# A change to a kernel

A Trainium2 kernel in Tile. Each change is traced through the code before it is run; then its result is given, and at the end why.

## The inputs

From the reference program:

~~~python
kernel_name = 'mk_cond_resid_d1_seqx_r2_26c2ff'
_drawn_inputs = setup_inputs
def setup_inputs(seed: int=0):
    np.random.seed(seed)
    _w = jnp.asarray
    def _rec_inputs():
        import jax
        import jax.numpy as jnp
        _rk = jax.random.key(seed)
        x = -0.000125 + 0.9999 * jax.random.normal(jax.random.fold_in(_rk, 1), (32, 512, 512), jnp.float32)
        _lenS = 512 - jax.random.randint(jax.random.fold_in(_rk, 7), (32,), 0, max(1, 512 // 4) + 1, jnp.int32)
        _lenS2 = 512 - jax.random.randint(jax.random.fold_in(_rk, 8), (32,), 0, max(1, 512 // 4) + 1, jnp.int32)
        cond_1024 = -0.00493535 + 1.00056 * jax.random.normal(jax.random.fold_in(_rk, 11), (32, 512), jnp.float32)
        return (x, cond_1024)
    x, cond_1024 = _rec_inputs()
    def _L0_cond_setup():
        import jax, jax.numpy as jnp
        import numpy as np
        import math
        N, T, D, H = (64, 256, 512, 512)
        def lstm_forward(x, h0, Wx, Wh, b):
            Hd = h0.shape[1]
            xW = jnp.einsum('ntd,dg->ntg', x, Wx) + b
            c0 = jnp.zeros_like(h0)
            def step(carry, xw_t):
                prev_h, prev_c = carry
                a = xw_t + prev_h @ Wh
                i = jax.nn.sigmoid(a[:, :Hd])
                f = jax.nn.sigmoid(a[:, Hd:2 * Hd])
                o = jax.nn.sigmoid(a[:, 2 * Hd:3 * Hd])
                g = jnp.tanh(a[:, 3 * Hd:])
                next_c = f * prev_c + i * g
                next_h = o * jnp.tanh(next_c)
                return ((next_h, next_c), next_h)
            (_, _), hs = jax.lax.scan(step, (h0, c0), jnp.swapaxes(xW, 0, 1))
            return jnp.swapaxes(hs, 0, 1)
        key = jax.random.key(seed)
        k1, k2, k3, k4 = jax.random.split(key, 4)
        x = jax.random.normal(k1, (N, T, D), dtype=jnp.float32)
        h0 = jax.random.normal(k2, (N, H), dtype=jnp.float32)
        Wx = jax.random.normal(k3, (D, 4 * H), dtype=jnp.float32) / math.sqrt(D)
        Wh = jax.random.normal(k4, (H, 4 * H), dtype=jnp.float32) / math.sqrt(H)
        b = jnp.zeros((4 * H,), dtype=jnp.float32)
        return {'x': x, 'h0': h0, 'Wx': Wx, 'Wh': Wh, 'b': b}
    _L0_cond_all = _L0_cond_setup()
    _L0_cond_in = {k: v for k, v in _L0_cond_all.items() if k in ('Wx', 'Wh', 'b')}
    del _L0_cond_all
    return {'x': x, 'cond_1024': cond_1024, 'L0_cond_Wx': _L0_cond_in['Wx'], 'L0_cond_Wh': _L0_cond_in['Wh'], 'L0_cond_b': _L0_cond_in['b']}
def setup_inputs(seed=0):
    import zlib
    import numpy as np
    out = dict(_drawn_inputs(seed))
    spreads = {'L0_cond_b': (0.0, 0.1)}
    factors = {}
    for name, (base, spread) in spreads.items():
        noise = np.random.default_rng([zlib.crc32(name.encode()), seed]).standard_normal(out[name].shape)
        drawn = base * np.exp(spread * noise) if base else spread * noise
        out[name] = jnp.asarray(drawn.astype(out[name].dtype))
    for name, factor in factors.items():
        out[name] = (out[name] * factor).astype(out[name].dtype)
    return out
~~~

## The kernel

This version passes the check below. Parts that the changes do not touch are left out, as marked.

~~~python
from bisect import insort
from contextlib import ExitStack
from itertools import count as count_from
import concourse.bass as bass
import concourse.tile as tile
from concourse import mybir
from concourse._compat import with_exitstack
F32 = mybir.dt.float32
AF = mybir.ActivationFunctionType
PSUM = bass.MemoryType.PSUM
DRAM = bass.MemoryType.DRAM
P = 128
B = 32
T = 512
NJ = 4
G = 4
IFG = 3 * P
ROW = 8
NROWS = T // ROW
C = 256
MO = 4
A_OPS = [('add', 2, 3), ('add', 1, 8), ('add', 0, 9), ('add', 6, 7), ('sub', 11, 0), ('sub', 6, 4), ('sub', 13, 2), ('sub', 12, 1), ('add', 1, 3), ('add', 13, 16), ('add', 5, 8), ('add', 3, 5), ('add', 4, 18), ('sub', 6, 0), ('sub', 4, 11), ('add', 5, 22), ('add', 19, 21), ('sub', 7, 19)]
A_OF = [0, 8, 0, 1, 9, 10, 11, 1, 12, 14, 15, 17, 16, 5, 13, 18, 2, 19, 20, 4, 21, 22, 23, 24, 25, 7]
B_OF = [[(2, 1), (3, 1)], [(6, 1)], [(3, 1), (0, -1)], [(4, 1), (6, 1)], [(0, 1), (6, 1)], [(0, 1)], [(1, 1), (3, 1)], [(4, 1), (7, -1)], [(1, 1), (3, 1), (4, 1), (6, 1), (5, -1), (7, -1)], [(3, 1), (0, -1)], [(4, 1), (6, 1), (5, -1), (7, -1)], [(0, 1), (7, -1)], [(4, 1), (0, -1)], [(5, 1)], [(3, 1), (7, -1)], [(1, 1), (6, 1), (2, -1)], [(2, 1), (6, -1)], [(1, 1), (6, 1), (2, -1), (5, -1)], [(2, 1), (1, -1)], [(1, 1)], [(0, 1), (2, 1), (5, 1), (7, 1), (1, -1), (3, -1), (4, -1), (6, -1)], [(1, 1), (3, 1), (7, -1)], [(7, 1)], [(1, 1), (4, 1), (6, 1), (2, -1), (5, -1), (7, -1)], [(4, 1), (7, -1)], [(5, 1), (7, 1), (1, -1), (3, -1)]]
C_OPS = [('sub', 4, 1), ('sub', 26, 3), ('sub', 26, 5), ('sub', 2, 28), ('sub', 3, 28), ('sub', 0, 29), ('sub', 29, 7), ('sub', 6, 32), ('add', 3, 32), ('sub', 33, 8), ('add', 8, 0), ('sub', 9, 27), ('add', 35, 10), ('sub', 11, 7), ('add', 37, 39), ('add', 27, 12), ('add', 39, 12), ('sub', 14, 40), ('sub', 13, 15), ('sub', 1, 15), ('sub', 16, 44), ('add', 1, 16), ('sub', 46, 17), ('sub', 45, 18), ('add', 13, 19), ('sub', 19, 49), ('sub', 20, 2), ('sub', 52, 42), ('sub', 21, 19), ('add', 6, 54), ('add', 14, 55), ('add', 14, 54), ('add', 53, 22), ('add', 55, 22), ('sub', 23, 17), ('add', 56, 60), ('add', 58, 61), ('add', 24, 61), ('add', 52, 63), ('sub', 63, 36), ('sub', 25, 57), ('sub', 25, 65)]
C_OF = [30, 38, 31, 34, 41, 48, 47, 43, 62, 50, 51, 59, 64, 66, 67, 56]
R = len(A_OF)
PAIR_A_OPS = [('add', 0, 1), ('add', 2, 3), ('add', 0, 3), ('sub', 1, 3), ('sub', 2, 0), ('sub', 5, 0), ('sub', 1, 9)]
PAIR_A_OF = [4, 5, 0, 1, 0, 3, 6, 7, 8, 8, 9, 3, 5, 10]
PAIR_B = [22, 5, 19, 13, 14, 12, 11, 24, 2, 16, 26, 17, 18, 1]
PAIR_C_OPS = [('add', 2, 3), ('add', 0, 4), ('add', 1, 4), ('add', 1, 5), ('add', 0, 5), ('add', 18, 6), ('sub', 16, 6), ('add', 19, 7), ('add', 20, 8), ('add', 2, 10), ('add', 23, 9), ('sub', 24, 11), ('add', 23, 12), ('add', 24, 12), ('add', 26, 13)]
PAIR_C_OF = [21, 14, 28, 15, 17, 25, 27, 22]
B_OF.append([(1, 1), (6, 1), (2, -1)])
PER = ROW * MO
HEAD = 6 * ROW
TAIL = 2 * ROW
NSB = (T - HEAD - TAIL) // PER
END = HEAD + NSB * PER
assert END + TAIL == T
LEAD = 25
NODES = 10
FIXED = 160
ROOM = 4300
FIRST_SUMS = 1200
BETWEEN = 1300
HEAD_ROOM = 5000
FILL_ROOM = 3000
HALF_ROOM = 2000
SPACING = 5
LATE_ORDER = (1, 0, 2, 3, (0, (0, 1)), (0, (2, 3)))
COPIED = (23, 24, 25)
SLACK = [2, 2, 2, 8]
PAIR_SLACK = [2, 6]
AHEAD = 5
RAW_FIRST = 4
def rows_by_use():
    found = []
    def visit(v):
        if v < 2 * MO:
            found.append(v // 2)
        else:
            visit(A_OPS[v - 2 * MO][1])
            visit(A_OPS[v - 2 * MO][2])
    for v in A_OF:
        visit(v)
    return list(dict.fromkeys(found))
ROWS_AT = rows_by_use()
PAIR_ROW = 2
UNITS = (
    [(0, 0), (1, 0)]
    + [(0, j) for j in range(1, NJ)]
    + [(1, j) for j in range(1, NJ)]
    + [(i, j) for i in range(2, PAIR_ROW) for j in range(NJ)]
)
EARLY = 2
RESIDENT = (0, 1, 5)
B_AT = [B_OF.index(b) for b in B_OF]
B_OPS = [
# ... lines 79 to 111 left out
    -26,
    (3, "add", 4, 6),
    -4,
    (4, "add", 0, 6),
    -5,
    (0, "add", 2, 3),
    -1,
]
def check_sums():
    value = {b: {b: 1} for b in range(8)}
    for op in B_OPS:
        if isinstance(op, int):
            continue
        n, how, a, b = op
        total = dict(value[a])
        for block, sign in value[b].items():
            total[block] = total.get(block, 0) + (sign if how == "add" else -sign)
        value[8 + n] = {block: sign for block, sign in total.items() if sign}
    for n, terms in enumerate(B_OF):
        assert len(terms) == 1 or value[8 + B_AT[n]] == dict(terms)
check_sums()
PAIR_AT = len(UNITS)
PAIRS = len(PAIR_A_OF)
SECOND_AT = PAIR_AT + PAIRS
OFF = 16
START_STEP = HEAD - LEAD
START = START_STEP + OFF
UNIT_AT = list(range(len(UNITS)))
def second_begin(n):
    return n + n * (START - SECOND_AT - PAIRS) // PAIRS
def begin(n):
    half, at = divmod(n, R // 2)
    return PER // 2 * half + at + (at >= 5) + (at >= 9)
def streamed(n):
    return len(B_OF[n]) > 1 or B_OF[n][0][0] not in RESIDENT
LAST = START + PER * (NSB - 1) + begin(R - 1)
HALVES = LAST + 3 - OFF
LOAD_AT = (2, 14, 15)
EARLY_SUMS = (
    (12, 2, 5, None, "sub", 4, 0),
    (16, 4, 6, 0, "sub", 2, 6),
    (7, 5, 6.5, 2, "sub", 4, 7),
    (2, 5, 7, 3, "sub", 3, 0),
    (15, 6, 7.5, 1, "sub", 1, 8),
    (17, 7, 8.5, 3, "sub", 9, 5),
    (18, 7, 9, 2, "sub", 2, 1),
    (14, 8, 9.5, None, "sub", 3, 7),
    (11, 8, 10, None, "sub", 0, 7),
)
LATE_SUMS = (
    (0, 16, 18, "add", 2, 3, True),
    (4, 19, 20, "add", 0, 6, True),
    (3, 22, 23, "add", 4, 6, True),
    (10, 25, 26, "sub", 8, 5, False),
    (10, 25, 27, "sub", 8, 7, True),
    (8, 29, 30, "add", 8, 1, False),
    (8, 29, 31, "add", 8, 3, True),
    (6, 33, 34, "add", 1, 3, True),
    (21, 36, 37, "sub", 8, 7, True),
    (25, 39, 40, "sub", 5, 8, True),
    (23, 44, 45, "sub", 8, 2, False),
    (23, 44, 46, "add", 8, 1, True),
    (20, 48, 49, "sub", 0, 8, False),
    (20, 48, 50, "sub", 8, 3, True),
)
RELOADS = ((42, 10),)
SINGLES = ((23, 22, 7), (24, 1, 6))
RELEASES = ((26, 4), (27, 6), (40, 7), (51, 2), (51, 3))
ROWS_IN = (0, 1, 2, 10)
DIRECT = (14, 12, 11)
EARLY_SINGLES = (1, 22)
XW_AT = 11
LATE_ROW = END // ROW
LATE_END = END + ROW + 4
LATE_AT = [LAST + 2 + SPACING * u for u in range(NJ + 2)]
LATE_PLAN = (
    ((1, 0), (1, 1), (5, 0)),
    ((5, 1), (6, 0), (6, 1)),
    ((7, 0), (7, 1)),
    ((2, 0), (2, 1), (3, 0)),
    ((3, 1), (4, 0), (4, 1)),
)
FILL_FROM, FILL_TO = LAST + 4, T - 3 + OFF
class Scheme:
    def __init__(self, mo, a_ops, a_of, b_of, c_ops, c_of, begin, late5, copied, slack):
        self.mo, self.a_ops, self.a_of, self.b_of, self.c_ops, self.c_of = mo, a_ops, a_of, b_of, c_ops, c_of
        self.begin, self.late5 = begin, late5
        r = self.r = len(a_of)
        self.node_uses = [a_of.count(v) for v in range(2 * mo + len(a_ops))]
        for _, a, b in a_ops:
            self.node_uses[a] += 1
            self.node_uses[b] += 1
        ready = list(range(r))
        for _, a, b in c_ops:
            ready.append(max(ready[a], ready[b]))
        self.by_ready = {n: [r + i for i in range(len(c_ops)) if ready[r + i] == n] for n in range(r)}
        uses = self.uses = [0] * len(ready)
        self.copied = set()
        for i, (_, a, b) in enumerate(c_ops):
            n = ready[r + i]
            uses[a] += 1
            uses[b] += 1
            for v, other in ((a, b), (b, a)):
                if v < r and (v != n or other == v or n in copied):
                    self.copied.add(v)
        for v in c_of:
            uses[v] += 1
            if v < r:
                self.copied.add(v)
        users = {v: [r + i for i, (_, a, b) in enumerate(c_ops) if v in (a, b)] for v in range(len(ready))}
        at_half = self.at_half = set()
        for v in range(len(ready) - 1, r - 1, -1):
            n = ready[v]
            if (n in c_ops[v - r][1:] and n not in copied) or any(ready[u] == n and u in at_half for u in users[v]):
                at_half.add(v)
        def done_at(n):
            return begin(n) + 4
        limit = self.limit = {}
        for v in range(len(ready) - 1, r - 1, -1):
            n = ready[v]
            limit[v] = min(
                [limit[u] if u not in at_half else done_at(ready[u]) for u in users[v]]
                + [done_at(n) + 1 + slack[at // NJ] for at, u in enumerate(c_of) if u == v]
            )
            if v not in at_half and limit[v] < done_at(n) + 2:
                at_half.add(v)
class Run:
    def __init__(self, scheme, at, row):
        self.scheme, self.at, self.row = scheme, at, row
CYCLE = Scheme(
    MO, A_OPS, A_OF, list(range(R)), C_OPS, C_OF, begin, lambda n: n % (R // 2) in (4, 8, 12), COPIED, SLACK
)
FIRST_PAIR, SECOND_PAIR = (
    Scheme(2, PAIR_A_OPS, PAIR_A_OF, PAIR_B, PAIR_C_OPS, PAIR_C_OF, begin, lambda n: False, (), slack)
    for begin, slack in ((lambda n: n, [2, 2]), (second_begin, PAIR_SLACK))
)
RUNS = [Run(FIRST_PAIR, PAIR_AT, PAIR_ROW), Run(SECOND_PAIR, SECOND_AT, PAIR_ROW + 2)] + [
    Run(CYCLE, START + PER * sb, HEAD // ROW + MO * sb) for sb in range(NSB)
]
AT_FIRST = ((4, (4,)), (3, (2, 3)), (2, (7,)), (0, (1,)), (1, (6,)), (0, (5,)))
IN_STEPS = ((4, (4,)), (2, (7,)), (0, (1,)), (1, (6,)), (0, (5,)), (1, (5,)), (3, (2, 3)))
# ... lines 253 to 264 left out
):
    nc = tc.nc
    const = ctx.enter_context(tc.tile_pool(name="const", bufs=1))
    xpool = ctx.enter_context(tc.tile_pool(name="xpool", bufs=7))
    spool = ctx.enter_context(tc.tile_pool(name="spool", bufs=4))
    rpool = ctx.enter_context(tc.tile_pool(name="rpool", bufs=1))
    upool = ctx.enter_context(tc.tile_pool(name="upool", bufs=1))
    opool = ctx.enter_context(tc.tile_pool(name="opool", bufs=2))
    work = ctx.enter_context(tc.tile_pool(name="work", bufs=1))
    dram = ctx.enter_context(tc.tile_pool(name="dram", bufs=1, space=DRAM))
    psum = ctx.enter_context(tc.tile_pool(name="psum", bufs=1, space=PSUM))
    gates = [psum.tile([P, G * P], F32, name=f"gates_{i}") for i in range(2)]
    accs = [psum.tile([P, 2, C], F32, name=f"acc_{i}") for i in range(2)]
    p5 = psum.tile([P, 2, C], F32, name="p5")
    pps = [psum.tile([P, 2, C], F32, name=f"pp_{i}") for i in range(3)]
    bias_t = const.tile([P, G * NJ], F32, name="bias_t")
    bias_sb = const.tile([P, G * P], F32, name="bias_sb")
    h_init = const.tile([P, NJ, B], F32, name="h_init")
    wh_sb = const.tile([P, NJ, NJ, 2 * C], F32, name="wh_sb")
    raw_sb = const.tile([P, 8, 4, C], F32, name="raw_sb")
    raw = [raw_sb[:, i] for i in range(8)]
    tt_sb = const.tile([P, 8, 4, C], F32, name="tt_sb")
    tt_ = [tt_sb[:, i] for i in range(8)]
    rows, xw, stored = {}, {}, {}
    def load_row(i, a=0, b=ROW, queue=nc.sync):
        if i not in rows:
            rows[i] = xpool.tile([P, ROW, NJ, B], F32, name=f"row_{i}", tag="row")
        queue.dma_start(
            out=rows[i][:, a:b].rearrange("p t q b -> p (t q b)"),
            in_=x[i][:, a * P : b * P],
        )
    xr = {}
    def load_residual(t):
        m = xr[t] = xr[t + 1] = opool.tile([P, 2, NJ, B], F32, name=f"xr_{t}", tag="xr")
        i, a = divmod(t, ROW)
        nc.sync.dma_start(
            out=m.rearrange("p t q b -> p (t q b)"),
            in_=x[i][:, a * P : (a + 2) * P],
        )
    load_row(0, 0, 4, nc.scalar)
    load_row(0, 4, 8, nc.scalar)
    c_init = work.tile([P, P], F32, name="c_init", tag="c", bufs=2)
# ... lines 307 to 321 left out
    def t_pair(j):
        w, t = raw_sb[:, j::NJ], tt_sb[:, j::NJ]
        return [
            lambda: nc.vector.tensor_sub(t[:, :, 0::3], w[:, :, 1::2], w[:, :, 0:2]),
            lambda: nc.vector.tensor_sub(t[:, :, 1], w[:, :, 3], t[:, :, 0]),
            lambda: nc.vector.tensor_sub(t[:, :, 2], w[:, :, 2], t[:, :, 1]),
        ]
    def t_sums(i):
        w, t = raw[i], tt_[i]
        return [
            lambda: nc.vector.tensor_sub(t[:, 0::3], w[:, 1::2], w[:, 0:2]),
            lambda: nc.vector.tensor_sub(t[:, 1], w[:, 3], t[:, 0]),
            lambda: nc.vector.tensor_sub(t[:, 2], w[:, 2], t[:, 1]),
        ]
    def raw_factor(i, s):
        return raw[i][:, {1: 0, 2: 2, 3: 3}[s]] if s in (1, 2, 3) else tt_[i][:, {4: 2, 5: 0, 6: 1, 7: 3}[s]]
    PLACE = {1: (0, 0), 5: (0, 1), 6: (0, 2), 4: (1, 0), 7: (1, 1), 2: (1, 2), 3: (1, 3)}
    kept = {
        n: (
            dram.tile([P, 3 * C], F32, name=f"keep_a_{n}"),
            dram.tile([P, 4 * C], F32, name=f"keep_b_{n}"),
        )
        for n in range(len(B_OF))
        if streamed(n) and B_AT[n] == n
    }
    def keep(n, parts):
        a, b = kept[n]
        if len(parts) == 2:
            nc.sync.dma_start(out=a, in_=parts[0].rearrange("p n c -> p (n c)"))
            nc.sync.dma_start(out=b, in_=parts[1].rearrange("p n c -> p (n c)"))
            return
        a, b = (t.rearrange("p (n c) -> p n c", c=C) for t in kept[n])
        for to, part in zip((a[:, 0:1], a[:, 1:3], b[:, 0:2], b[:, 2:4]), parts):
            nc.sync.dma_start(out=to, in_=part)
    def parts_of(i):
        return raw[i][:, 0:1], tt_[i][:, 0:2], tt_[i][:, 2:4], raw[i][:, 2:4]
    def ring(n, name):
        return (
            rpool.tile([P, 3, C], F32, name=f"wa_{name}", tag="wa", bufs=3),
            rpool.tile([P, 4, C], F32, name=f"wb_{name}", tag="wb", bufs=4),
        )
    def views(t):
        a, b = t
        return (a[:, 0:1], a[:, 1:3]) + ((b[:, 0:2], b[:, 2:4]) if b is not None else ())
    def sources(u):
        return parts_of(u) if isinstance(u, int) else u if len(u) == 4 else views(u)
    def combine(engine, to, how, a, b, parts):
        for part in parts:
            fn = engine.tensor_add if how == "add" else engine.tensor_sub
            fn(sources(to)[part], sources(a)[part], sources(b)[part])
    state = {}
    A_PART, B_PART, WHOLE = (0, 1), (2, 3), (0, 1, 2, 3)
    scratch = []
    def scratch_tile(i):
        return xpool.tile([P, ROW, NJ, B], F32, name=f"scratch_{i}", tag="row").rearrange("p t q b -> p (t q b)")
    def scratch_set(a, b):
        return a.rearrange("p (n c) -> p n c", c=C)[:, 0:3], b.rearrange("p (n c) -> p n c", c=C)
    late, stored_sums = [], set()
    def keep_now(n, t):
        keep(n, sources(t) if isinstance(t, int) else t)
        stored_sums.update((n, half) for half in range(2))
    def make(n, at, by, to, how, a, b, keeps=True):
        done = []
        def part(k):
            t = to()
            combine(nc.vector, t, how, a() if callable(a) else a, b() if callable(b) else b, (k,))
            done.append(k)
            if keeps and len(t) == 4:
                dst = kept[n][k // 2].rearrange("p (n c) -> p n c", c=C)
                nc.sync.dma_start(out=dst[:, ((0, 1), (1, 3), (0, 2), (2, 4))[k][0] : ((0, 1), (1, 3), (0, 2), (2, 4))[k][1]], in_=t[k])
            elif keeps and k % 2:
                nc.sync.dma_start(out=kept[n][k // 2], in_=t[k // 2].rearrange("p n c -> p (n c)"))
            if keeps and k % 2:
                stored_sums.add((n, k // 2))
        for k in range(4):
            push(
                by + k / 8,
                (1 if k == 0 else 2) * C,
                lambda k=k: part(k),
                lambda _, k=k: state["window"] >= at and len(done) == k,
            )
    def in_ring(n):
        job = jobs[PAIR_AT + PAIR_B.index(n)]
        def to():
            if not hasattr(job, "ring"):
                job.ring = ring(None, f"make_{n}")
            return job.ring
        return to
    S = [lambda i=i: scratch[i] for i in range(5)]
    def reload(n, t):
        for to, k in zip(t, kept[n]):
            nc.sync.dma_start(out=to.rearrange("p n c -> p (n c)"), in_=k)
    def head(v):
        state["window"] = v
        if v == 2:
            tiles = []
            for i in range(2):
                k = PAIR_ROW + 1 + i
                rows[k] = xpool.tile([P, ROW, NJ, B], F32, name=f"row_{k}", tag="row")
                tiles.append(scratch_tile(i))
            unit_free.append(rows[PAIR_ROW + 2].rearrange("p (h t) q b -> p h (t q b)", h=2))
            scratch.extend(ring(None, name) for name in ("early_0", "early_1"))
            in_ring(12)()
            extra.append(tiles[0].rearrange("p (h c) -> p h c", h=2))
            scratch.append(scratch_set(tiles[1], tiles[0]))
            spread = [upool.tile([P, 2, C], F32, name=f"early_{i}", tag="xw", bufs=4) for i in range(4)]
            scratch.append((spread[0][:, 0:1], *spread[1:]))
            late.append(tiles[1])
            for args in EARLY_SUMS:
                n, at, by, to, how, a, b = args
                make(n, at, by, S[to] if isinstance(to, int) else in_ring(n), how, *(u if u < 8 else S[u - 8] for u in (a, b)))
        if v == PAIR_AT + 4:
            pair_free.extend(
                spool.tile([P, 2, 2 * C], F32, name=f"slot_h{i}", tag="sums", bufs=2) for i in range(2)
            )
        if v == PAIR_AT + 5:
            pair_free.extend(t for t in unit_free if any(t is u for u in spare + pair_slots))
            pair_free.append(extra[0])
        if v == OFF:
            scratch.append(scratch_set(late[0], scratch_tile(2)))
            for n, at, by, how, a, b, keeps in LATE_SUMS:
                make(n, at, by, S[4], how, *(u if u < 8 else S[4] for u in (a, b)), keeps)
        for at, n in RELOADS:
            if v == at:
                reload(n, scratch[4])
        for at, n, i in SINGLES:
            if v == at:
                keep_now(n, i)
        for at, i in RELEASES:
            if v == at:
                free.extend(as_slot(t[i]) for t in (raw, tt_))
        if v == SECOND_AT + 8:
            assert len(pair_free) == 6
            pair_free[:] = [t for t in pair_free if t is not extra[0]]
            for t in pair_free:
                if any(t is u for u in pair_slots):
                    node_free.extend(pair[:, e] for pair, u in zip(node_pairs[3:], pair_slots) if u is t for e in range(2))
                else:
                    free.append(t)
            pair_free.clear()
    def inner_sums(a, s):
        v = nc.vector
        return [s[:, g] for g in range(4)], [
            lambda: v.tensor_add(s[:, 0], a(1, 0), a(1, 1)),
            lambda: v.tensor_sub(s[:, 1], s[:, 0], a(0, 0)),
            lambda: v.tensor_sub(s[:, 2], a(0, 0), a(1, 0)),
            lambda: v.tensor_sub(s[:, 3], a(0, 1), s[:, 1]),
        ]
    def block(src):
        return lambda g, e: src[:, 4 * g : 4 * g + 4, e]
    def raw_block(i, k):
        return rows[i][:, :, 2 * k : 2 * k + 2]
    due, order = [], count_from(0)
    def push(window, columns, fn, ready):
        insort(due, (window, next(order), columns, fn, ready))
    def run_due(v, room):
        i = spent = 0
        while i < len(due):
            window, _, columns, fn, ready = due[i]
            if window > v and (columns + FIXED > room - spent or not ready(v)):
                i += 1
                continue
            assert ready(window)
            due.pop(i)
            fn()
            spent += columns + FIXED
            i = 0
        return spent
    nodes, node_uses = {}, {}
    node_pairs = [const.tile([P, 2, ROW, 2, B], F32, name=f"nodes_{i}") for i in range(NODES // 2)]
    node_free = [pair[:, e] for pair in node_pairs[:3] for e in range(2)]
    def node(sb, v):
        if v < 2 * sb.scheme.mo:
            return raw_block(sb.row + v // 2, v % 2)
        return nodes[sb, v]
    def node_done(sb, v):
        if v < 2 * sb.scheme.mo:
            return
        node_uses[sb, v] -= 1
        if node_uses[sb, v] == 0:
            node_free.append(nodes.pop((sb, v)))
    def push_sums(job, sb, n):
        mo, a_ops, a_of = sb.scheme.mo, sb.scheme.a_ops, sb.scheme.a_of
        def want(v):
# ... lines 506 to 511 left out
            def make():
                dst = nodes[sb, v] = node_free.pop(0)
                fn = nc.vector.tensor_add if how == "add" else nc.vector.tensor_sub
                fn(dst, node(sb, a), node(sb, b))
                node_done(sb, a)
                node_done(sb, b)
            push(
                job.w,
                4 * P,
                make,
                lambda _: len(node_free) > 0 and all(u < 2 * mo or (sb, u) in nodes for u in (a, b)),
            )
        want(a_of[n])
        s = job.sums = [None] * 4
        def push_sum(i, fn):
            def go():
                s[i] = spool.tile([P, 4, B], F32, name=f"s{i}_{sb.at}_{n}", tag=f"s{i}", bufs=(4, 6, 4, 4)[i])
                fn(nc.vector, block(node(sb, a_of[n])))
            push(
                job.w + i,
                P,
                go,
                lambda v: v + 1 >= job.w + i
                and (a_of[n] < 2 * mo or (sb, a_of[n]) in nodes)
                and (i % 2 == 0 or s[i // 2] is not None),
            )
        push_sum(0, lambda v, a: v.tensor_add(s[0], a(1, 0), a(1, 1)))
# ... lines 539 to 541 left out
    def left(a, s, sums):
        if s in (1, 2, 4):
            return a(*{1: (0, 0), 2: (0, 1), 4: (1, 1)}[s])
        return sums[{5: 0, 6: 1, 7: 2, 3: 3}[s]]
    jobs = {}
    count = 0
    def new_job(w, late5=False):
        nonlocal count
        job = Job()
        job.w, job.w5 = w, w + late5
        job.acc = accs[w % 2][:, w // 2 % 2]
        job.pp = pps[2 * count % 3], pps[(2 * count + 1) % 3]
        count += 1
        jobs[w] = job
        return job
    def product(job, s, part=None):
        early = job.w < EARLY
        first = gates[job.w].rearrange("p (n c) -> p n c", c=C) if early else job.pp[0]
# ... lines 560 to 568 left out
        for m, (a, w) in enumerate(job.factors(s)):
            if part not in (None, m):
                continue
            for t in range(4):
# ... lines 573 to 580 left out
    def products(v):
        for late, ss in AT_FIRST if v < OFF else IN_STEPS:
            job = jobs.get(v - late)
            for s in ss if job and job.w < LATE_AT[0] else ():
                if job.w < EARLY and s not in (4, 7):
# ... lines 586 to 588 left out
                if s == 4:
                    job.release()
        for late, parts in enumerate(LATE_PLAN):
            job = jobs.get(v - late)
            for s, part in parts if job and job.w >= LATE_AT[0] else ():
                product(job, s, part)
# ... lines 595 to 608 left out
    def evacuate_at_first(v):
        finish_halves(v)
        second_sum(v)
        third_sum(v)
        job = jobs.get(v - 1)
        if job and job.w >= EARLY:
            copy_first(job)
            copy_fifth(job)
    def finish_halves(v):
        taken = 0
        for half, late in ((1, 5), (0, 4)):
            job = jobs.get(v - late)
            if job:
                taken += job.finish(half)
        return taken
    def second_sum(v):
        job = jobs.get(v - 2)
        if not job or job.w < EARLY:
            return 0
        nc.vector.tensor_add(job.pu[:, 1], job.acc, job.p5)
        return C + FIXED
    def third_sum(v):
        job = jobs.get(v - 3)
        if not job:
            return 0
        if job.w >= EARLY:
            nc.scalar.copy(job.pp[0], job.pu)
        nc.scalar.copy(job.pp[1][:, 0], job.acc)
        nc.vector.tensor_add(job.pp[1][:, 1], job.acc, job.p5)
        return C + FIXED
    def copy_first(job):
        job.pu = upool.tile([P, 2, C], F32, name=f"pu_{job.w}", tag="pu", bufs=4)
        nc.scalar.copy(job.pu[:, 0], job.acc)
    def copy_fifth(job):
        job.p5 = upool.tile([P, C], F32, name=f"p5_{job.w}", tag="p5", bufs=4)
        nc.scalar.copy(job.p5, p5[:, job.w if job.w < EARLY else 0])
    spare = [const.tile([P, 2, 2 * C], F32, name="slot")]
# ... lines 646 to 651 left out
    def as_slot(t):
        return t.rearrange("p (h n) c -> p h (n c)", h=2)
    def store(i, j, f):
        if i not in stored:
            stored[i] = dram.tile([ROW, P, 2 * C], F32, name=f"xw_{i}", tag="xw", bufs=8)
        to = stored[i].rearrange("(g t) p c -> t p g c", g=2)
        for t in range(4):
            nc.sync.dma_start(out=to[t, j * B : (j + 1) * B], in_=f[t * B : (t + 1) * B])
    def store_half(i, h, js, f):
        if i not in stored:
            stored[i] = dram.tile([ROW, P, 2 * C], F32, name=f"xw_{i}", tag="xw", bufs=8)
        to = stored[i].rearrange("(u g t) p c -> u t p g c", u=2, g=2)
        for at, j in enumerate(js):
            for t in range(2):
                lo = (2 * at + t) * B
                nc.sync.dma_start(out=to[h, t, j * B : (j + 1) * B], in_=f[lo : lo + B])
    def half_block(src, h):
        return lambda g, e: src[:, 4 * h + 2 * g : 4 * h + 2 * g + 2, e]
    def half_factors(i, h, js, made):
        return lambda s: [
            (left(half_block(raw_block(i, k), h), s, made[k]), [raw_factor(NJ * k + j, s) for j in js])
            for k in range(2)
        ]
    def finish_unit(job, i, j, pool=unit_free):
        def finish(half):
# ... lines 677 to 683 left out
            if half:
                if isinstance(j, tuple):
                    store_half(i, *j, job.f)
                else:
                    store(i, j, job.f)
                pool.append(job.f)
            return 0
        return finish
    sums, left_uses, moved = {}, {}, set()
    def last_use(sb, v):
        c = sb.scheme
        return [u for u in (c.c_ops[v - c.r][1:] if v >= c.r else ()) if left_uses.get((sb, u)) == 1 and u not in c.c_of]
    def slot(sb, v):
        ends = last_use(sb, v)
        if ends:
            sums[sb, v] = sums[sb, ends[0]]
            moved.add((sb, ends[0]))
        else:
            sums[sb, v] = sb.pool.pop(0)
        left_uses[sb, v] = sb.scheme.uses[v]
    def used(sb, v):
        if (sb, v) in left_uses:
            left_uses[sb, v] -= 1
            if left_uses[sb, v] == 0:
                f = sums.pop((sb, v))
                if (sb, v) not in moved:
                    sb.pool.append(f)
    def put_out(sb, v):
        for at, u in enumerate(sb.scheme.c_of):
            if u == v:
                i, j = divmod(at, NJ)
                store(sb.row + i, j, sums[sb, v])
                used(sb, v)
    def add(c, v):
        return nc.vector.tensor_add if c.c_ops[v - c.r][0] == "add" else nc.vector.tensor_sub
    def finish_late(job, i, j):
        finish = finish_unit(job, i, j, free)
        def both(half):
            return finish(0) + finish(1) if half else 0
        return both
    def finish_product(job, sb, n):
        c = sb.scheme
        def finish(half):
# ... lines 727 to 731 left out
            def source(v):
                return pp if v == n else sums[sb, v][:, half]
# ... lines 734 to 747 left out
            for v in c.by_ready[n]:
# ... lines 749 to 751 left out
                def go(v=v):
                    _, a, b = c.c_ops[v - c.r]
                    slot(sb, v)
                    add(c, v)(sums[sb, v], sums[sb, a], sums[sb, b])
                    used(sb, a)
                    used(sb, b)
                    put_out(sb, v)
                push(
                    sb.at + c.limit[v] - 0.5,
                    8 * P,
                    go,
                    lambda at, v=v: all((sb, u) in sums for u in c.c_ops[v - c.r][1:])
                    and (last_use(sb, v) or len(sb.pool) > (at < sb.at + c.limit[v] - 0.5)),
                )
            return taken
        return finish
    def flat(bank):
        return bank if len(bank.shape) == 2 else bank.rearrange("p n c -> p (n c)")
    def direct(t, bank, qs=range(4), cols=slice(0, 2 * C)):
        i, a = divmod(t, ROW)
# ... lines 772 to 782 left out
    def keep_direct(t, bank, room):
        xw[t] = room
        nc.vector.tensor_add(xw[t], flat(bank), bias_sb)
    pieces = [(t, q, e) for t in range(LATE_END, T) for q in range(NJ) for e in (slice(0, C), slice(C, 2 * C))]
    whole, given = [], [0, 0]
    total = len(pieces) + len(LATE_AT) * sum(len(parts) for parts in LATE_PLAN)
    tail_banks = accs[(LATE_AT[0] + 1) % 2], pps[(2 * (len(UNITS) + 2 * PAIRS + R * NSB) + 2) % 3]
    def tail_room():
        if not node_free:
            f = free.pop(0)
            node_free.extend(f[:, e].rearrange("p (t e b) -> p t e b", t=ROW, e=2) for e in range(2))
        return node_free.pop(0).rearrange("p t e b -> p (t e b)")
    def tail_products(v):
# ... lines 796 to 802 left out
        while pieces and given[0] < goal:
# ... lines 804 to 806 left out
            if q == NJ - 1 and cols.stop == 2 * C:
                whole.append(t)
    def fill_bias(t):
        xw[t] = upool.tile([P, G * P], F32, name=f"xw_{t}", tag="xw", bufs=4)
        nc.scalar.copy(xw[t], bias_sb)
    def load_xw(t):
        i, a = divmod(t, ROW)
        nc.gpsimd.dma_start(out=xw[t], in_=stored[i][a], accum_op=mybir.AluOpType.add)
    halves = gates[HALVES % 2], gates[(HALVES + 1) % 2]
    HP = P // 2
    def half(a, m):
        return a.rearrange("p (g u) -> p g u", u=P)[:, :, m * HP : (m + 1) * HP]
    def bank_half(m):
        return halves[m][:, 0 : G * HP].rearrange("p (g u) -> p g u", u=HP)
    def seed_half(t, m):
        if t < T:
            nc.scalar.copy(bank_half(m), half(xw[t], m))
    def seed_first(t):
        if t == HALVES:
            seed_half(t, 0)
        elif t < HALVES:
            nc.scalar.copy(gates[t % 2][:, 0:IFG], xw[t][:, 0:IFG])
    def seed_last(t):
        if t == HALVES:
            seed_half(t, 1)
        elif t < HALVES:
            nc.scalar.copy(gates[(t + 1) % 2][:, IFG:], xw[t][:, IFG:])
    state.update(c=c_init, ht=h_init)
    ig = work.tile([P, P], F32, name="ig")
    def h_part(t):
        for g, cols in ((gates[t % 2], slice(0, IFG)), (gates[(t + 1) % 2], slice(IFG, G * P))):
            for k in range(NJ):
                for j in range(NJ):
                    nc.tensor.matmul(
                        g[j * B : (j + 1) * B, cols],
                        state["ht"][:, k, :],
                        wh_sb[:, k, j, cols],
                        start=False,
                        stop=True,
                        skip_group_check=True,
                    )
    def h_halves(t):
        for ks in ((0, 1), (2, 3)):
            for m in range(2):
                for k in ks:
                    for j in range(NJ):
                        nc.tensor.matmul(
                            bank_half(m)[j * B : (j + 1) * B],
                            state["ht"][:, k, :],
                            half(wh_sb[:, k, j], m),
                            start=False,
# ... lines 858 to 860 left out
    def x_last():
        state["x"] = work.tile([P, P], F32, name="x_last")
        nc.vector.transpose(state["x"], xr[T - 1][:, 1].rearrange("p q b -> p (q b)"))
    def cell(t):
        n, tt = divmod(t, ROW)
        s = work.tile([P, G, P], F32, name=f"s_{t}", tag="s")
        fc = work.tile([P, P], F32, name=f"fc_{t}", tag="fc")
        c = work.tile([P, P], F32, name=f"c_{t}", tag="c", bufs=2)
        tc_t, h = ig, fc
        ht = work.tile([P, NJ, B], F32, name=f"ht_{t}", tag="ht", bufs=3)
# ... lines 871 to 874 left out
        nc.scalar.activation(s[:, 3], o, AF.Sigmoid)
        nc.vector.tensor_mul(fc, s[:, 1], state["c"])
        nc.vector.tensor_mul(ig, s[:, 0], s[:, 2])
        nc.vector.tensor_add(c, fc, ig)
        nc.scalar.activation(tc_t, c, AF.Tanh)
        nc.vector.tensor_mul(h, s[:, 3], tc_t)
        nc.vector.transpose(ht.rearrange("p q b -> p (q b)"), h)
        state["c"], state["ht"] = c, ht
        put_step(t)
    def cell_halves(t):
        n, tt = divmod(t, ROW)
        s = work.tile([P, G, P], F32, name=f"s_{t}", tag="s")
        fc = work.tile([P, P], F32, name=f"fc_{t}", tag="fc")
        c = work.tile([P, P], F32, name=f"c_{t}", tag="c", bufs=2)
        ht = work.tile([P, NJ, B], F32, name=f"ht_{t}", tag="ht", bufs=3) if t < T - 1 else None
        us = [slice(m * HP, (m + 1) * HP) for m in range(2)]
        def gates_of(m):
            g, u = bank_half(m), us[m]
            nc.scalar.activation(s[:, 0:2, u], g[:, 0:2], AF.Sigmoid)
            nc.scalar.activation(s[:, 2, u], g[:, 2], AF.Tanh)
            nc.scalar.activation(s[:, 3, u], g[:, 3], AF.Sigmoid)
        def sums_of(m):
            u = us[m]
            nc.vector.tensor_mul(fc[:, u], s[:, 1, u], state["c"][:, u])
            nc.vector.tensor_mul(ig[:, u], s[:, 0, u], s[:, 2, u])
            nc.vector.tensor_add(c[:, u], fc[:, u], ig[:, u])
        def end_of(m):
            u = us[m]
            nc.vector.tensor_mul(fc[:, u], s[:, 3, u], ig[:, u])
            if t == T - 1:
                nc.vector.tensor_add(ig[:, u], fc[:, u], state["x"][:, u])
            else:
                nc.vector.transpose(ht[:, 2 * m : 2 * m + 2].rearrange("p q b -> p (q b)"), fc[:, u])
# ... lines 908 to 924 left out
        end_of(1)
        state["c"], state["ht"] = c, ht
        put_step(t)
    def put_step(t):
        n, tt = divmod(t, ROW)
        ht = state["ht"]
        if tt % 2 == 0:
            state["oc"] = opool.tile([P, 2, NJ, B], F32, name=f"oc_{t}", tag="oc")
        (nc.gpsimd if t < T - 3 else nc.vector).tensor_add(state["oc"][:, tt % 2], xr[t][:, tt % 2], ht)
        if tt % 2 == 1 or t == T - 2:
            m = tt % 2 + 1
            nc.sync.dma_start(
                out=out[n][:, (tt + 1 - m) * P : (tt + 1) * P],
                in_=state["oc"][:, 0:m].rearrange("p t q b -> p (t q b)"),
            )
    for u, (i, j) in zip(UNIT_AT, UNITS):
        job = new_job(u)
        job.kind = (i, j)
    for run in RUNS:
        for n in range(run.scheme.r):
            job = new_job(run.at + run.scheme.begin(n), run.scheme.late5(n))
            job.kind = (run, n)
    for w, j in zip(LATE_AT, LATE_ORDER):
        job = new_job(w, True)
        job.kind = (None, j)
        job.acc, job.pp = jobs[LATE_AT[0]].acc, jobs[LATE_AT[0]].pp
    head_sums = {}
    def prepare(v):
        job = jobs.get(v)
        ops = []
        if job is None or job.w >= PAIR_AT:
            return ops
        i, j = job.kind
        x = lambda g, e: rows[i][:, 4 * g : 4 * g + 4, e::2]
        if i not in head_sums:
            both = spool.tile([P, 4, 4, 2, B], F32, name=f"s_h{i}", tag="sums", bufs=2)
            head_sums[i], ops = inner_sums(x, both)
        job.factors = lambda s: [
            (left(x, s, head_sums[i])[:, :, k], raw_factor(NJ * k + j, s)) for k in range(2)
        ]
        job.finish = finish_unit(job, i, j)
        job.release = lambda: None
        return ops
    later = [w for w in sorted(jobs) if w >= PAIR_AT]
    def announce(v):
        while later and later[0] <= v + AHEAD:
            job = jobs[later.pop(0)]
            describe(job, *job.kind)
    def describe_half(job, h, js):
        row = LATE_ROW + 1
        if not late_half:
            def begin():
                f = free.pop(0).rearrange("p k (g t b) -> p k g t b", g=8, t=2)
                for k in range(2):
                    made, more = inner_sums(half_block(raw_block(row, k), h), f[:, k, 0:4])
                    late_half.append(made)
                    half_ops.extend(more)
                half_ops.pop(0)()
            for m in range(8):
                push(
                    job.w - 3 + m / 4,
                    P // 2,
                    lambda m=m: begin() if m == 0 else half_ops.pop(0)(),
                    lambda v, m=m: v >= job.w - 3 and (len(half_ops) == 8 - m or m == 0),
                )
        job.factors = lambda s: half_factors(row, h, js, late_half)(s)
        job.finish = finish_late(job, row, (h, js))
    late_half, half_ops = [], []
    def describe_late(job, j):
        def make(i):
            def begin():
                if not late_pairs:
                    assert len(node_free) == NODES
                    node_free.clear()
                    late_pairs.extend(node_pairs)
                tt_[i] = late_pairs.pop(0).rearrange("p m t e b -> p (m t e b)").rearrange("p (n c) -> p n c", c=C)
                ops.extend(t_sums(i))
                ops.pop(0)()
            ops = []
            late_made[i] = []
            for m, columns in enumerate((2 * C, C, C)):
                def go(m=m):
                    (begin if m == 0 else ops.pop(0))()
                    late_made[i].append(m)
                push(
                    job.w - 2 + 0.75 * m,
                    columns,
                    go,
                    lambda v, m=m: v >= LAST + 4 and len(late_made[i]) == m,
                )
        if isinstance(j, tuple):
# ... lines 1016 to 1020 left out
        if job.w == LATE_AT[0]:
            def both():
                f = free.pop(0).rearrange("p k (g t b) -> p k g t b", g=4, t=4)
                for k in range(2):
                    head_sums[LATE_ROW, k], more = inner_sums(block(raw_block(LATE_ROW, k)), f[:, k])
                    late_ops.extend(more)
                late_ops.pop(0)()
            for m in range(8):
                push(
                    job.w - 2 + m / 4,
                    P,
                    lambda m=m: both() if m == 0 else late_ops.pop(0)(),
                    lambda v, m=m: v >= job.w - 2 and (len(late_ops) == 8 - m or m == 0),
                )
        job.factors = lambda s: [
# ... lines 1036 to 1039 left out
    def describe(job, sb, n):
        if sb is None:
            describe_late(job, n)
            return
        factor = B_AT[sb.scheme.b_of[n]]
        job.factor, job.kept = factor, kept.get(factor)
        direct = sb.scheme is FIRST_PAIR and factor in DIRECT
        if direct or factor in EARLY_SINGLES and sb.scheme in (FIRST_PAIR, SECOND_PAIR) and job.w < SECOND_AT + 4:
            job.kept = None
        if direct:
            right = lambda s: job.ring[PLACE[s][0]][:, PLACE[s][1]]
        elif job.kept is None:
            right = lambda s: raw_factor(B_OF[factor][0][0], s)
        else:
# ... lines 1054 to 1060 left out
    def fetch(v):
        job = jobs.get(v + 2)
        if job and LATE_AT[0] > job.w >= PAIR_AT and job.kept:
            assert {(job.factor, 0), (job.factor, 1)} <= stored_sums, (v, job.factor)
            job.ring = [rpool.tile([P, 3, C], F32, name=f"wa_{job.w}", tag="wa", bufs=3), None]
            nc.sync.dma_start(out=job.ring[0].rearrange("p n c -> p (n c)"), in_=job.kept[0])
        job = jobs.get(v)
        if job and LATE_AT[0] > job.w >= PAIR_AT and job.kept:
            job.ring[1] = rpool.tile([P, 4, C], F32, name=f"wb_{job.w}", tag="wb", bufs=4)
# ... lines 1070 to 1072 left out
        for i in [i for i in range(8) if i not in RESIDENT][2 * (v - LAST) - 2 : 2 * (v - LAST)] if v > LAST else ():
# ... lines 1074 to 1076 left out
            else:
                raw[i] = rpool.tile([P, 4, C], F32, name=f"raw_again_{i}", tag="wb", bufs=4)
# ... lines 1079 to 1084 left out
    with tc.manual_schedule():
        warm = work.tile([P, G, P], F32, name="warm", tag="s")
# ... lines 1087 to 1093 left out
                z.unsqueeze(1).to_broadcast([P, times, z.shape[1]]),
                start=True,
                stop=True,
            )
        made = [prepare(v) for v in range(EARLY)]
        first, second = jobs[0], jobs[1]
        parts = [t_sums(i) for i in (0, NJ)]
        for k in range(2):
            product(first, 1, k)
            product(first, 2, k)
        copy_first(first)
        for op in parts[0]:
            op()
        made[0].pop(0)()
        parts[1].pop(0)()
        made[0].pop(0)()
        parts[1].pop(0)()
        product(first, 5)
        copy_fifth(first)
        product(first, 6)
        made[0].pop()()
        product(first, 3)
        product(second, 1)
        copy_first(second)
        product(second, 2)
        nc.vector.tensor_add(first.pu[:, 1], first.acc, first.p5)
        parts[1].pop()()
        made[0].pop()()
        for op in (*made[1][:2], made[1][3], made[1][2]):
            op()
        product(second, 5)
        copy_fifth(second)
        product(second, 6)
        product(second, 3)
        more = [op for j in range(1, NJ) for op in t_pair(j)]
        more.pop(0)()
        nc.vector.tensor_add(second.pu[:, 1], second.acc, second.p5)
        for v in range(EARLY, OFF):
            head(v)
            if v == NJ + 2:
                nc.vector.transpose(
                    bias_sb.rearrange("p (m l) -> p m l", l=B),
                    bias_t.unsqueeze(2).to_broadcast([P, G * NJ, B]),
                )
            if v == XW_AT - 1:
                for t in range(4):
                    fill_bias(t)
            announce(v)
            if v == XW_AT:
                for t in range(3):
                    load_xw(t)
            run_due(v + 1, 0)
            evacuate_at_first(v)
            for op in prepare(v):
                op()
            for op in more[: NJ + EARLY - v - (v == EARLY)]:
                more.pop(0)()
            run_due(v + 1, FILL_ROOM if v < PAIR_AT else 0)
            products(v)
            fetch(v)
        seed_first(0)
        seed_last(0)
        seed_first(1)
        for k in range(T):
            if k % 2 == 0 and k + 2 < T:
                load_residual(k + 2)
            (h_part if k < HALVES else h_halves)(k)
            v = k + OFF
            if v < START + 14:
                head(v)
            announce(v)
            for op in prepare(v):
                op()
            room = HEAD_ROOM if v < START - 4 else ROOM if k < HALVES - 1 else HALF_ROOM
            run_due(v, room - evacuate(v, room))
            products(v)
            tail_products(v)
            if k + 3 < LATE_END:
                load_xw(k + 3)
            fetch(v)
            if k == T - 2:
                x_last()
            if k + 4 < LATE_END:
                fill_bias(k + 4)
            (cell if k < HALVES else cell_halves)(k)
            seed_first(k + 2)
            seed_last(k + 1)
        assert not due
_INS = ["x", "cond_1024", "L0_cond_Wx", "L0_cond_Wh", "L0_cond_b"]
def _laid_out(name, a):
    import numpy as _np
    if name == "x":
        a = a.reshape(B, NROWS, ROW, NJ, NJ, B).transpose(1, 3, 5, 2, 4, 0).reshape(NROWS, P, ROW * P)
    elif name == "cond_1024":
        a = a.reshape(B, NJ, NJ, B).transpose(1, 3, 2, 0).reshape(P, P)
# ... lines 1189 to 1198 left out
def kernel(**inputs):
# ... lines 1200 to 1206 left out
    for name in _INS:
        a = _laid_out(name, _np.asarray(inputs[name]))
        arrays[f"in_{name}_dram"] = a
        args.append(nc.dram_tensor(f"in_{name}_dram", a.shape, _mybir.dt.from_np(a.dtype), kind="ExternalInput").ap())
    args.append(nc.dram_tensor("out_0_dram", (NROWS, P, ROW * P), F32, kind="ExternalOutput").ap())
# ... lines 1212 to 1221 left out
~~~

## The check

Each version is built for the chip and then run in the instruction-level simulator with its race detector on. The run must end, and the outputs must be finite and agree with the reference within bounds. A version can fail by a data race, a semaphore race, a deadlock, NaN or inf, wrong values, a read of memory that it has not written, or a refusal by the build. The simulator fills memory that was never written with NaN and refuses most reads of bytes that still belong to an earlier tile. Tile gives a tile its slot at its first write; tiles of one tag take their slots in the order in which the code first writes them, while other ready work may be reordered; a deadlock over slots is found when the kernel is built.

## Change 1, to the kernel above

~~~diff
--- before.py
+++ after.py
@@ -26,9 +26,9 @@
 C_OF = [30, 38, 31, 34, 41, 48, 47, 43, 62, 50, 51, 59, 64, 66, 67, 56]
 R = len(A_OF)
 PAIR_A_OPS = [('add', 0, 1), ('add', 2, 3), ('add', 0, 3), ('sub', 1, 3), ('sub', 2, 0), ('sub', 5, 0), ('sub', 1, 9)]
-PAIR_A_OF = [4, 5, 0, 1, 0, 3, 6, 7, 8, 8, 9, 3, 5, 10]
-PAIR_B = [22, 5, 19, 13, 14, 12, 11, 24, 2, 16, 26, 17, 18, 1]
-PAIR_C_OPS = [('add', 2, 3), ('add', 0, 4), ('add', 1, 4), ('add', 1, 5), ('add', 0, 5), ('add', 18, 6), ('sub', 16, 6), ('add', 19, 7), ('add', 20, 8), ('add', 2, 10), ('add', 23, 9), ('sub', 24, 11), ('add', 23, 12), ('add', 24, 12), ('add', 26, 13)]
+PAIR_A_OF = [4, 5, 0, 3, 0, 6, 1, 7, 8, 8, 9, 3, 5, 10]
+PAIR_B = [22, 5, 19, 12, 14, 11, 13, 24, 2, 16, 26, 17, 18, 1]
+PAIR_C_OPS = [('add', 2, 6), ('add', 0, 4), ('add', 1, 4), ('add', 1, 3), ('add', 0, 3), ('add', 18, 5), ('sub', 16, 5), ('add', 19, 7), ('add', 20, 8), ('add', 2, 10), ('add', 23, 9), ('sub', 24, 11), ('add', 23, 12), ('add', 24, 12), ('add', 26, 13)]
 PAIR_C_OF = [21, 14, 28, 15, 17, 25, 27, 22]
 B_OF.append([(1, 1), (6, 1), (2, -1)])
 PER = ROW * MO
@@ -153,10 +153,10 @@
     (7, 5, 6.5, 2, "sub", 4, 7),
     (2, 5, 7, 3, "sub", 3, 0),
     (15, 6, 7.5, 1, "sub", 1, 8),
-    (17, 7, 8.5, 3, "sub", 9, 5),
+    (14, 7, 8.5, None, "sub", 3, 7),
     (18, 7, 9, 2, "sub", 2, 1),
-    (14, 8, 9.5, None, "sub", 3, 7),
-    (11, 8, 10, None, "sub", 0, 7),
+    (11, 8, 9.5, None, "sub", 0, 7),
+    (17, 8, 10, 3, "sub", 9, 5),
 )
 LATE_SUMS = (
     (0, 16, 18, "add", 2, 3, True),
@@ -450,7 +450,7 @@
         for at, i in RELEASES:
             if v == at:
                 free.extend(as_slot(t[i]) for t in (raw, tt_))
-        if v == SECOND_AT + 8:
+        if v == SECOND_AT + 6:
             assert len(pair_free) == 6
             pair_free[:] = [t for t in pair_free if t is not extra[0]]
             for t in pair_free:
@@ -1135,13 +1135,11 @@
                     bias_sb.rearrange("p (m l) -> p m l", l=B),
                     bias_t.unsqueeze(2).to_broadcast([P, G * NJ, B]),
                 )
-            if v == XW_AT - 1:
-                for t in range(4):
-                    fill_bias(t)
+            if XW_AT <= v + 1 < XW_AT + 4:
+                fill_bias(v + 1 - XW_AT)
             announce(v)
-            if v == XW_AT:
-                for t in range(3):
-                    load_xw(t)
+            if XW_AT <= v < XW_AT + 3:
+                load_xw(v - XW_AT)
             run_due(v + 1, 0)
             evacuate_at_first(v)
             for op in prepare(v):
~~~

### Trace

1. Hunks in order.
 - PAIR_A_OF, PAIR_B, PAIR_C_OPS: the order of the 14 pair products changes at positions 3, 5 and 6. This moves the steps at which factors 12, 11 and 13 are used in both pair runs.
 - EARLY_SUMS: sum 14 goes to (7, 8.5), sum 11 to (8, 9.5), sum 17 to (8, 10). Touched: `rpool` tags `wa` (bufs=3) and `wb` (bufs=4), `upool` tag `xw` (bufs=4), and the kept DRAM of 14, 11 and 17.
 - `head`: `pair_free` is handed over at SECOND_AT + 6 instead of + 8.
 - Main head loop: `fill_bias(0..3)` is spread over v = 10..13 and `load_xw(0..2)` over v = 11..13. Touched: tag `xw`.

2. Does the pair algebra still hold? Old position 3 was (A 1, B 13), 5 was (A 3, B 12), 6 was (A 6, B 11). New 3 is (3, 12), 5 is (6, 11), 6 is (1, 13). The relabelling is therefore 3→6, 5→3, 6→5. In C_OPS, `('add', 2, 3)` becomes `('add', 2, 6)`, (1, 5) becomes (1, 3), (0, 5) becomes (0, 3), (18, 6) becomes (18, 5), and (16, 6) becomes (16, 5). Intermediate numbers from 14 up are unchanged and C_OF needs no change. The values agree.

3. Are the direct factors made before use? UNITS has 2 + 3 + 3 + 0 = 8 entries, so PAIR_AT = 8. Factor 12 is used at w = 11, 14 at w = 12, 11 at w = 13. The sums are forced by `run_due(v + 1, 0)`: 12 by 5.375, 14 by 8.875 (v = 8 at the latest), 11 by 9.875 (v = 9). All precede their products.

4. When does sum 17 run now? `make` pushes four parts with windows 10, 10.125, 10.25 and 10.375, ready once `state["window"] >= 8`. The second call has `FILL_ROOM if v < PAIR_AT else 0`, so from v = 8 no room is given, and `columns + FIXED > room - spent` skips everything not yet forced. Part 0 runs at v = 9 (`run_due(10, 0)`), and parts 1 to 3 at v = 10 (`run_due(11, 0)`).

5. Does `fill_bias` collide with 17 in tag `xw`? Sum 17 writes S[3], the four `early_i` tiles of tag `xw`, part k into tile k. `fill_bias(0)` comes at v = 10, before that step's `run_due`, and needs one slot. Part 0 wrote `early_0` at v = 9 and nothing touches it later except its outgoing DMA, issued already. `fill_bias(1)` comes at v = 11, after parts 1 to 3. Tiles 2 and 3 follow at v = 12 and 13. Each slot has its last access earlier in the program. `load_xw(0)` at v = 11 follows the fill at v = 10, `load_xw(2)` at v = 13 follows the fill at v = 12, and k = 0 loads 3, filled at v = 13. This closes.

6. Who reads the source of 17? The tuple is `(17, 8, 10, 3, "sub", 9, 5)`, so a = 9 is S[1]. `scratch.extend(ring(None, name) for name in ("early_0", "early_1"))` makes S[1] the ring `early_1`, one `wa` tile and one `wb` tile. Sum 15 writes it: 1 − (2 − 6) = 1 + 6 − 2. Then 17 = that − 5, as B_OF[17] says. The value is right, but `early_1` now lives until the last part of 17. By `views`, parts 0 and 1 read the `wa` tile and parts 2 and 3 the `wb` tile. The `wa` tile is last read by part 1, window 10.125, at v = 10.

7. Count the `wa` slots, three in all, by first write.
 - Sum 12 (by 5): `wa_make_12`, first slot. Its products come at w = 11: s = 1 and 5 at v = 11, s = 6 at v = 12. It is held to v = 12.
 - Sum 16 (by 6): `wa_early_0`, second slot. Its last vector read is sum 15, windows 7.5 to 7.875, forced at v = 7.
 - Sum 15 (by 7.5): `wa_early_1`, third slot, held until 17 part 1.
 - Sum 14 (by 8.5, ready at v = 7): `wa_make_14`. `run_due(8, 0)` at v = 7 runs the rest of 15 first, so the slot of `early_0` comes back once its DMA out ends. Fine. It is held to w = 12 and s = 6 at v = 13.
 - Sum 11 (windows 9.5 to 9.875): `wa_make_11`, first written at v = 9. The holders are `make_12`, `make_14` and `early_1`. No fourth slot exists.

8. Which holder can let go before that write? `make_12` and `make_14` wait for matmuls of v = 11 to 13, whose left factors come from vector sums written later in the code. `early_1` waits for 17 part 1 at window 10.125. The due list is sorted by window, so 11 part 0 (9.5) is emitted before 17 part 0 (10) and part 1 (10.125), all through `nc.vector`. The write of `make_11` needs a slot that only a later instruction of the same vector queue frees.

9. Could 17 have run earlier, or 11 later? 17 is not ready at v = 7 (`at` = 8) and there is no room at v = 8 or 9. 11 likewise is not ready at v = 7 and is forced at v = 9. The order is fixed. In the old table 17 ran by 8.875, before 14 at 9.5 and 11 at 10, so both early rings were free. Could the builder move 17 part 1 ahead of the stalled write? The code is inside `tc.manual_schedule()`, whose name points to the written order, though that leaves some doubt. The Trainium skill's SBUF and PSUM pages do not say; its PSUM page states that the VectorE queue is strict FIFO, which does not settle whether the builder keeps this order.

10. `wb` has four slots: `make_12`, `early_0`, `early_1`, `make_14`, and `make_11` takes the one of `early_0`, last read by sum 15. This closes.

11. The `pair_free` hand-over at SECOND_AT + 6 = 28: the last first-pair product is at w = 21, done at 25, and outputs have limit up to 28. `head(28)` asserts `len(pair_free) == 6`. With HEAD_ROOM = 5000 at v = 27 the last sums may run early if ready. Lines of `finish_product` are left out, so this stays open; a failure would be a build refusal, met after v = 9 in tracing but without firm evidence.

12. Weighing: the pair relabelling and the `xw` staggering are sound. The strongest fault is the slot cycle on `wa`: sum 11 claims a third direct ring while `early_1` still waits for sum 17. It follows in written order on every schedule that keeps vector order. The assertion in step 11 is only possible. The forecast is a deadlock over slots, found when the kernel is built.

Verdict before the run: it deadlocks (chance of passing: 17 in 100).

### Result

The version deadlocked.

~~~text
DeadlockException: Deadlock detected!
Tile wa_make_11_760 (needed by I-762, InstTensorTensor from kernel.py::371) is waiting for a slot of tag 'wa' of pool 'rpool' (bufs=3); all of that tag's slots are held by wa_early_1_304, wa_make_12_306, wa_make_14_623.
If the tiles on a line above must be live at the same time, raise bufs= for their tag or give some of them another tag.
  line 1210, in kernel: with _tile.TileContext(nc) as tc:
~~~

## Trying a fix

Steps 7 to 9 of the trace already found this fault: `wa_make_11_760` waits while `wa_early_1_304`, `wa_make_12_306` and `wa_make_14_623` hold the 3 `wa` slots. Sum 17 must finish reading `early_1` before sum 11 first writes its ring.

~~~diff
--- before.py
+++ after.py
@@ -156,6 +156,6 @@
     (14, 7, 8.5, None, "sub", 3, 7),
     (18, 7, 9, 2, "sub", 2, 1),
-    (11, 8, 9.5, None, "sub", 0, 7),
-    (17, 8, 10, 3, "sub", 9, 5),
+    (17, 8, 9.5, 3, "sub", 9, 5),
+    (11, 8, 10, None, "sub", 0, 7),
 )
 LATE_SUMS = (
~~~

All parts of 17 (windows 9.5 to 9.875) now come at v = 9 before 11 (10 to 10.375), so the `early_1` slot can return. Sum 11 ends at v = 10, before its product at v = 13, and 17 ends before `fill_bias(0)`. The later fetches fit three `wa` and four `wb` slots. The printed pair sums appear to be finished by v = 26, before the hand-over at 28; left-out lines keep some risk there and in the second pair's pool. Chance of passing: 83 in 100.

The patched version passed the check.

The run passed, so the build found slots for the whole order and the outputs agreed; the patched version was not run on a chip. The patch cures the fault. It gives up sum 17's place as last in `EARLY_SUMS`, while sum 14 stays ahead of it. The other hunks were run only together, and the forecast on the second pair's pool leaned on left-out lines.

## Why change 1 failed

The deciding rule comes from the code and the message: with all slots of a tag held, the first write of a further tile must not be what every last use that would free a slot has to wait for, whether by the order of one queue, where that order is fixed, or through work that depends on that write. `push` sorts by window, so here, where both sums are ready from v = 8 and no room is given, the window decides which of sums 11 and 17 is emitted first. Before the change, sum 17's window of 8.5 protected these lines. The repair puts sum 17 before sum 11 again without silencing the check.

On a chip. The build stops while the instructions are being ordered, so no program exists and nothing reaches a chip.

The trace in hindsight. The forecast was right. Steps 7 and 8 decided it, and both hold. Step 9 left a doubt whether the builder could move sum 17 forward; the message settles it, since the tile still waits. Step 9's reading of `tc.manual_schedule()` was a guess from its name. Step 11's hand-over rested on left-out `finish_product` lines. The patched version keeps `SECOND_AT + 6` and passes, so `assert len(pair_free) == 6` held.

To carry over. When a table of timed sums is reordered, list the tiles of each ring tag by first write and check that, when the next tile needs a slot, some holder's last use can finish without waiting for that tile's first write, either on the same queue or through a dependency.
